# A change to a kernel

A Trainium2 kernel in raw Bass. Each change is traced through the code before it is run; then its result is given, and at the end why.

## The inputs

From the reference program:

~~~python
kernel_name = 'mk_conv_preact_d4_conv_nhwc64_r2_b68665'
~~~

The reference program's inputs, by name, type and shape:

~~~text
x: float32 [1, 256, 256, 32]
L0_conv_src_mask: int32 [1, 256]
L0_conv_norm_scale: float32 [32]
L0_conv_norm_bias: float32 [32]
L0_conv_Wl: float32 [32, 64]
L0_conv_bl: float32 [64]
L0_conv_Wr: float32 [32, 64]
L0_conv_br: float32 [64]
L0_conv_Wlg: float32 [32, 64]
L0_conv_blg: float32 [64]
L0_conv_Wrg: float32 [32, 64]
L0_conv_brg: float32 [64]
L0_conv_Wog: float32 [32, 64]
L0_conv_bog: float32 [64]
L0_conv_out_norm_scale: float32 [64]
L0_conv_out_norm_bias: float32 [64]
L0_conv_Wo: float32 [64, 32]
L0_conv_bo: float32 [32]
L1_conv_src_mask: int32 [1, 256]
L1_conv_norm_scale: float32 [32]
L1_conv_norm_bias: float32 [32]
L1_conv_Wl: float32 [32, 64]
L1_conv_bl: float32 [64]
L1_conv_Wr: float32 [32, 64]
L1_conv_br: float32 [64]
L1_conv_Wlg: float32 [32, 64]
L1_conv_blg: float32 [64]
L1_conv_Wrg: float32 [32, 64]
L1_conv_brg: float32 [64]
L1_conv_Wog: float32 [32, 64]
L1_conv_bog: float32 [64]
L1_conv_out_norm_scale: float32 [64]
L1_conv_out_norm_bias: float32 [64]
L1_conv_Wo: float32 [64, 32]
L1_conv_bo: float32 [32]
L2_conv_src_mask: int32 [1, 256]
L2_conv_norm_scale: float32 [32]
L2_conv_norm_bias: float32 [32]
L2_conv_Wl: float32 [32, 64]
L2_conv_bl: float32 [64]
L2_conv_Wr: float32 [32, 64]
L2_conv_br: float32 [64]
L2_conv_Wlg: float32 [32, 64]
L2_conv_blg: float32 [64]
L2_conv_Wrg: float32 [32, 64]
L2_conv_brg: float32 [64]
L2_conv_Wog: float32 [32, 64]
L2_conv_bog: float32 [64]
L2_conv_out_norm_scale: float32 [64]
L2_conv_out_norm_bias: float32 [64]
L2_conv_Wo: float32 [64, 32]
L2_conv_bo: float32 [32]
L3_conv_W_in: float32 [32, 128]
L3_conv_conv_w: float32 [64, 4]
L3_conv_conv_b: float32 [64]
L3_conv_W_x: float32 [64, 34]
L3_conv_W_dt: float32 [2, 64]
L3_conv_b_dt: float32 [64]
L3_conv_A_log: float32 [64, 16]
L3_conv_D_skip: float32 [64]
L3_conv_W_out: float32 [64, 32]
~~~

## The kernel

This version passes the check below. Parts that the changes do not touch are left out, as marked.

~~~python
from contextlib import ExitStack
import concourse.bass as bass
from concourse import mybir
P = 128
F32 = mybir.dt.float32
BF16 = mybir.dt.bfloat16
I32 = mybir.dt.int32
ALU = mybir.AluOpType
ACT = mybir.ActivationFunctionType
def mamba_layer(nc, shared, dt_dram, out):
    T, N = out.shape[2], out.shape[1]
    DM = 32
    D = 64
    TAPS = 4
    G = 4
    NG = N // G
    SUB = 2
# ... lines 18 to 20 left out
    DG = 8
    S = 2 * DG
# ... lines 23 to 25 left out
    LAG = 5
    AHEAD = 2
    DGS = (0, 4, 1, 5, 2, 6, 3, 7)
    POOL_U = (5, 10, 15)
    UB_RING = 2
    with ExitStack() as ctx:
        def sb(name, shape, dt=F32):
            return ctx.enter_context(nc.sbuf_tensor("m_" + name, shape, dt))
        def ps(name, shape, dt=F32):
            return ctx.enter_context(nc.psum_tensor("m_" + name, shape, dt))
# ... lines 36 to 51 stand in the diff
        dtx = [sb(f"dtx{i}", [P, W]) for i in range(2)]
        bs = [sb(f"bs{q}", [P, W]) for q in range(2)]
        cs = [sb(f"cs{q}", [P, W]) for q in range(2)]
        dtb = [sb(f"dtb{i}", [P, W]) for i in range(DTB_RING)]
        da = sb("da", [P, DA_RING, 2 * SUB, T])
        hs = sb("hs", [P, H_RING, W])
        ub = [sb(f"ub{i}", [P, W]) for i in range(UB_RING)]
        zeros = sb("zeros", [P, 2 * SUB])
        gated = sb("gated", [P, W])
        fin = sb("fin", [P, HALF])
# ... lines 62 to 114 stand in the diff
        (dt_spread, xg_ready, xg_first, dtx_ready,
         b_ready, da_ready, u_done, ub_ready, h_ready, hc_ready, hc_used,
         y_taken, y_gated, o_ready, fin_done, stored) = map(sem, names)
        misc_ready = [sem(f"misc_ready{i}") for i in range(2)]
        misc_used = [sem(f"misc_used{i}") for i in range(2)]
        dt_stored = [sem(f"dt_stored{i}") for i in range(2)]
        dtb_loaded = [sem(f"dtb_loaded{i}") for i in range(DTB_RING)]
# ... lines 122 to 205 left out
        with nc.Block() as block:
            @block.tensor
            def _(pe):
# ... lines 209 to 282 left out
                def steps(k, par, s, first, last):
                    if s == "drain":
                        late = range(S + 1 - LAG, S, 2)
# ... lines 286 to 327 left out
            def _(a):
# ... lines 329 to 336 left out
                def pre(k, par, op):
# ... lines 338 to 351 left out
                    elif op == "silu x":
                        for q in range(2):
                            a.wait_ge(misc_ready[q], use(k, "x") + 1)
                            nc.scalar.activation(act[par][:, half(q)], misc[q][:, :], ACT.Silu,
                                                 bias=conv_b).then_inc(misc_used[q], 1)
# ... lines 357 to 361 left out
                    elif op == "silu":
# ... lines 363 to 366 left out
                        for q in range(2):
                            a.wait_ge(misc_ready[q], use(k, "x") + 1)
                            nc.scalar.activation(act[par][:, half(q)], misc[q][:, :], ACT.Silu,
                                                 bias=conv_b).then_inc(misc_used[q], 1)
# ... lines 371 to 417 left out
                def decay(k, par, s, first):
# ... lines 419 to 430 left out
                    nc.scalar.activation(to[:, :, 1:T], rows, ACT.Exp, scale=a_neg[:, dg:dg + 1]).then_inc(da_ready, 1)
                def decays_of(s):
                    late = [s + 1] if (s + 1) % S in POOL_U else []
                    return late + ([s + AHEAD] if (s + AHEAD) % S not in POOL_U else [])
# ... lines 435 to 440 left out
                def post(k, par, op):
# ... lines 442 to 446 left out
                    nc.scalar.copy(fin[:, :], py[0 if k == CHUNKS - 1 else 1][:, :]).then_inc(fin_done, 1)
                schedule("scalar", pre, steps, post)
            @block.vector
            def _(v):
                def first_xg(q):
# ... lines 452 to 458 stand in the diff
                def first_dtx(q):
                    v.wait_ge(misc_used[q], use(0, "dt") + 1)
                    nc.vector.tensor_tensor(dtx[0][:, half(q)], dt[:, half(q)], act[0][:, half(q)], ALU.mult).then_inc(dtx_ready, 1)
                def pre(k, par, op):
                    if op in ("xg0", "xg1"):
                        first_xg(int(op[2]))
                    else:
                        first_dtx(int(op[3]))
                def steps(k, par, s, first, last):
                    g = S * k + s
                    q, dg = divmod(s, DG)
                    if dg == 0:
                        v.wait_ge(misc_used[0], use(k, f"bq{q}") + 1)
                        v.wait_ge(misc_used[1], use(k, f"bq{q}") + 1)
                    decays, products = da[:, s % DA_RING, :, :].rearrange("p r t -> p (r t)"), pb[s % 2][:, :]
                    if s in POOL_U:
                        j = pool_products(k, s)
                        v.wait_ge(ub_ready, j + 1)
                        decays, products = pb[s % 2][:, :], ub[j % UB_RING][:, :]
                    else:
                        j = dve_products(k, s)
                        v.wait_ge(b_ready, j + 1)
                        nc.vector.tensor_tensor(products, products, bs[q][:, :], ALU.mult).then_inc(u_done, 1)
                        v.wait_ge(u_done, j + 1)
                    v.wait_ge(da_ready, g + 1)
                    if not (first and s < H_RING):
                        v.wait_ge(hc_used, g - H_RING + 1)
                    nc.vector.tensor_tensor_scan(hs[:, g % H_RING, :], decays, products, 0.0, ALU.mult, ALU.add).then_inc(h_ready, 1)
                schedule("vector", pre, steps, None)
            @block.gpsimd
            def _(g_):
                def steps(k, par, s, first, last):
                    g = S * k + s
                    q, dg = divmod(s, DG)
                    if dg == 0:
                        g_.wait_ge(misc_used[0], use(k, f"cq{q}") + 1)
                        g_.wait_ge(misc_used[1], use(k, f"cq{q}") + 1)
                    g_.wait_ge(h_ready, g + 1)
                    nc.gpsimd.tensor_tensor(hs[:, g % H_RING, :], hs[:, g % H_RING, :], cs[q][:, :],
                                            ALU.mult).then_inc(hc_ready, 1)
                def gate(k, par, q):
                    g_.wait_ge(y_taken, 2 * k + q + 1)
                    g_.wait_ge(misc_used[q], use(k, "z") + 1)
                    nc.gpsimd.tensor_tensor(gated[:, half(q)], gated[:, half(q)], act[par][:, W + q * HALF:W + (q + 1) * HALF],
                                            ALU.mult).then_inc(y_gated, 1)
                def pre(k, par, op):
                    if op == "gate0":
                        return gate(k, par, 0)
                    if op[0] == "u":
                        j, q = pool_products(k, int(op[1:])), int(op[1:]) // DG
                        for n in range(2):
                            g_.wait_ge(misc_used[n], use(k, op) + 1)
                        nc.gpsimd.tensor_tensor(ub[j % UB_RING][:, :], ub[j % UB_RING][:, :], bs[q][:, :], ALU.mult).then_inc(ub_ready, 1)
                        return
                    q = int(op[3])
                    g_.wait_ge(misc_used[q], use(k, "dt") + 1)
                    nc.gpsimd.tensor_tensor(dtx[par][:, half(q)], dt[:, half(q)], act[par][:, half(q)], ALU.mult).then_inc(dtx_ready, 1)
                schedule("gpsimd", pre, steps, lambda k, par, op: gate(k, par, 1))
            @block.sync
            def _(sp):
                def steps(k, par, s, first, last):
                    g = S * k + s
                    q, i = divmod(s, DG)
                    if s == (2 if first else 0):
                        sp.wait_ge(dt_stored[par], stores_of(k, par))
                    if first and s < 2:
                        return
                    if not (first and s < DTB_RING):
                        sp.wait_ge(da_ready, g - DTB_RING + 1)
                    dg = DGS[i]
                    rows = dt_dram[par, q, DG * dg:DG * dg + DG, :, :].rearrange("d n c -> d (n c)")
                    sp.dma_start(dtb[s % DTB_RING][:, :],
                                 bass.AP(rows.tensor, rows.offset, [[0, P // DG], [W, DG], [1, W]])
                                 ).then_inc(dtb_loaded[s % DTB_RING], 16)
                def pre(k, par, op):
                    for q in range(2):
                        sp.wait_ge(misc_used[q], use(k, "dt") + 1)
                    if not early(k, 2):
                        sp.wait_ge(da_ready, S * (k - 1))
                    for n in range(2):
                        sp.dma_start(dt_dram[par, :, :, n, :].rearrange("q d c -> d q c"),
                                     dt[D * n:D * n + D, :].rearrange("d (q c) -> d q c", q=2)).then_inc(dt_stored[par], 16)
                def post(k, par, op):
                    sp.wait_ge(fin_done, k + 1)
                    for g in range(G):
                        sp.dma_start(out[:, SUB * k + g * NG:SUB * k + g * NG + SUB, :],
                                     fin[DM * g:DM * g + DM, :].rearrange("p (n t) -> p n t", n=SUB)).then_inc(stored, 16)
                schedule("sync", pre, steps, post)
                sp.wait_ge(stored, 16 * G * CHUNKS)
ROWS = COLS = 256
C = 32
HID = 64
# ... lines 551 to 554 left out
UNITS = 16
LAYERS = 3
# ... lines 557 to 559 left out
HC = 4
WIN_B = P - 2 * BAND
ROW_C = ROWS - 16
def triangle_layers(nc, w, scratch, x3, shared):
# ... lines 564 to 566 left out
    with ExitStack() as ctx:
        def sb(name, shape, dt=F32):
            return ctx.enter_context(nc.sbuf_tensor("t_" + name, shape, dt))
        def sem(name):
            return ctx.enter_context(nc.semaphore("t_" + name))
# ... lines 572 to 584 left out
        avg, center32, mean32, center64 = (sb(n, [P, P]) for n in ("avg", "center32", "mean32", "center64"))
# ... lines 586 to 593 left out
        stats = shared.stats
        bias, mean_var, group_dev, eps = (small[:, a:b] for a, b in ((0, 5), (5, 7), (7, 9), (9, 11)))
        gn_scale, gn_mean, norm_b = (small[:, i:i + 1] for i in (11, 12, 13))
        bank = [ctx.enter_context(nc.psum_tensor(f"t_bank{i}", [P, UNIT], F32)) for i in range(8)]
# ... lines 598 to 607 left out
        def x_unit(n):
            o = BAND + n * UNIT
            return xc[:, o:o + UNIT]
        def xn_unit(n):
            return xn[:, n * UNIT:(n + 1) * UNIT]
        def first_row(n, p):
            return P * (n // UNITS) + HID * p + 4 * (n % UNITS)
# ... lines 615 to 624 left out
        BLOCKS1 = [list(range(8 * b, 8 * b + 8)) for b in range(4)]
        BLOCKS3 = [list(range(a, b)) for a, b in ((0, 8), (8, 14), (14, 22), (22, 28), (28, 32))]
# ... lines 627 to 631 left out
        def plan():
# ... lines 633 to 650 left out
            at = 0
            for b, blk in enumerate(BLOCKS3):
                root = A3_STEP[blk[-1]] + (2 if blk[-1] < A3[-1] else 1)
                steps[root]["root3"].append(b)
                at = max(at, root)
                for n in blk[::2]:
                    steps[at + 1]["bc3"] += [n, n + 1]
                    at += 2 if at < 69 else 1
            per_step = [0] * 2 + [3] * 10 + [2]
            where = [s for k, s in zip(per_step, range(30, 43)) for _ in range(k)]
# ... lines 661 to 666 left out
        STEPS = plan()
        LOADS = [[] for _ in STEPS]
        for n in A3:
            LOADS[A3_STEP[n] - {14: 3, 15: 2}.get(n, 1)].append(n)
        tile_step = {t: s for s, st in enumerate(STEPS) for t in st["band"]}
        def band_bank(t):
            st = STEPS[tile_step[t]]
            j = st["band"].index(t)
            return ((1, 7, 0) if tile_step[t] >= LAST_C1 else (0, 7))[j] if tile_step[t] < A3_STEP[0] else (7, 2, 3)[j]
        def bc1_bank(n):
# ... lines 677 to 683 stand in the diff
            tiles, gates, late_gates, squares, blocks = 0, 0, 0, 0, 0
            release = {}
            last_tile, last_gate = {}, {}
            stores, loads = [0] * T_RING, [0] * T_RING
            win_loads, win_stores = [0] * W_RING, [0] * W_RING
# ... lines 689 to 692 left out
            def take_tile(key):
# ... lines 694 to 696 left out
                at[key] = slot
# ... lines 698 to 715 left out
            for l in range(LAYERS):
# ... lines 717 to 779 left out
                for q in range(TILES // 2):
                    slot = chunks % W_RING
                    chunks += 1
                    at[l, "chunk", q] = slot
# ... lines 784 to 788 left out
            return use, at, release
        use, at, release = numbering()
        last_chunk = TILES // 2 - 1
        full = [sem(f"full{i}") for i in range(8)]
        free = [sem(f"free{i}") for i in range(8)]
        tile_stored = [sem(f"tile_stored{i}") for i in range(T_RING)]
        tile_loaded = [sem(f"tile_loaded{i}") for i in range(T_RING)]
        win_loaded = [sem(f"win_loaded{i}") for i in range(W_RING)]
        win_stored = [sem(f"win_stored{i}") for i in range(W_RING)]
        x_loaded = [sem(f"x_loaded{i}") for i in range(4)]
# ... lines 799 to 808 stand in the diff
            (w_o, "w_o"), (vec32, "vec32"), (vec64, "vec64"), (mask_i, "mask_rows"), (mask_ki, "mask_cols"))
        ALL_W = 16 * len(layer_loads)
        L_STORES = LC_LOADS = 4
        CORNER_LOADS = 8
        def tile_free(eng, key):
# ... lines 814 to 817 left out
            if kind == "r":
                eng.wait_ge(tile_stored[at[before]], use[l, "stored", n, p])
            else:
                eng.wait_ge(full[2], use[l, "y1", n])
        X_GROUP = lambda n: 0 if n < 16 else 1 if n < 24 else 2 if n < 28 else 3
        def hand_over(eng, lo, hi, groups=range(COLS // HID), arrived=shared.x_in):
            for g in groups:
                eng.dma_start(shared.xm[C * g:C * g + C, lo:hi, :], x3[:, lo:hi, HID * g:HID * g + HID]
                              ).then_inc(arrived, 16)
        with nc.Block() as block:
            @block.sync
            def _(sp):
                for part in range(4):
                    o = 16 * COLS * part
                    sp.dma_start(xc[:, BAND + o:BAND + o + 16 * COLS], w["x_cm"][:, o:o + 16 * COLS]).then_inc(x_loaded[part], 16)
                def store_right(l, n):
                    for p in range(2):
                        sp.wait_ge(free[2 + p], use[l, "val", n, p])
# ... lines 836 to 838 left out
                def out_stored(l, q):
                    for slot in range(W_RING):
                        sp.wait_ge(win_stored[slot], use[l, "outs", q][slot])
# ... lines 842 to 870 left out
                def store_x(n):
                    sp.wait_ge(x_done, 2 * UNITS * (LAYERS - 1) + n + 1)
                    for g in range(4):
                        row = first_row(n, g // 2) + (g % 2 ^ n % 2)
                        sp.dma_start(x3[:, row:row + 3:2, :],
                                     x_unit(n)[C * g:C * g + C, :].rearrange("c (r k) -> c r k", r=2)).then_inc(x_stored[X_GROUP(n)], 16)
                for l in range(LAYERS):
                    if l > 0:
                        sp.wait_ge(full[3], use[l - 1, "y2", 2 * UNITS - 1])
                        sp.wait_ge(free[3], use[l - 1, "y2", 2 * UNITS - 1])
                    for dst, name in layer_loads:
                        sp.dma_start(dst[tuple(slice(None) for _ in dst.shape)], w[f"l{l}_{name}"]).then_inc(w_loaded, 16)
                    for s, st in enumerate(STEPS):
# ... lines 884 to 890 left out
                        if l == LAYERS - 1:
                            if s == 61:
                                t = TILES - 1
                                sp.wait_ge(full[band_bank(t)], use[l, "band", t])
                                for dst, name in shared.weights:
# ... lines 896 to 901 stand in the diff
            def _(pe):
                def wait_bank(b, key):
                    if use[key] > 1:
                        pe.wait_ge(free[b], use[key] - 1)
                def prepare(l):
                    pe.wait_ge(stat_done, 2 * l + 1)
                    wait_bank(0, (l, "mean"))
                    nc.tensor.matmul(bank[0][:, 0:1], avg[:, :], mean_var[:, 0:1], start=True, stop=True).then_inc(full[0], 1)
                    pe.wait_ge(stat_done, 2 * l + 2)
                    wait_bank(1, (l, "dev"))
                    nc.tensor.matmul(bank[1][:, 0:1], avg[:, :], group_dev[:, 1:2], start=True, stop=True).then_inc(full[1], 1)
# ... lines 913 to 915 left out
                def bias_columns(l):
                    pe.wait_ge(w_loaded, ALL_W * (l + 1))
                    wait_bank(3, (l, "bias"))
# ... lines 919 to 1012 left out
                for l in range(LAYERS):
                    prepare(l)
                    for s, st in enumerate(STEPS):
# ... lines 1016 to 1053 left out
                        for n in st["y1"]:
                            wait_bank(2, (l, "y1", n))
# ... lines 1056 to 1059 left out
                        for n in st["y1"]:
                            output(2, n, w_o, [tile[:, at[l, "v", n, p], :] for p in range(2)]).then_inc(full[2], 1)
                        for n in st["y2"]:
                            output(3, n, w_ob, [gate_slot(at[l, "open", n, p]) for p in range(2)]).then_inc(full[3], 1)
# ... lines 1064 to 1075 left out
                        for n in st["v1"]:
                            b, i = in_block1[n]
                            cg = 32 * (i % 4)
                            if i == 0:
                                first_square(l, "root1", b)
                            if n % 4 == 0:
                                pe.wait_ge(sq1_done, 2 * UNITS * l + n + 4)
                            nc.tensor.matmul(bank[6][cg:cg + 32, :], var1[:, i // 4, :], sq[:, at[l, "sq1", n] % SQ_RING, :],
# ... lines 1084 to 1089 stand in the diff
                    a.dma_start(dst[tuple(slice(None) for _ in dst.shape)], w[name]).then_inc(consts, 16)
                LOGS, SIGS = "natural_log_exp_and_others", "sigmoid_and_others"
                loaded_set = [None]
                def tables(name):
                    if loaded_set[0] != name:
                        a.preload_act_table_set(name)
                        loaded_set[0] = name
                def norm_root(l):
                    tables(LOGS)
                    a.wait_ge(full[1], use[l, "dev"])
                    if l == 0:
                        a.wait_ge(zeroed, 1)
                    nc.scalar.activation(gn_scale[:, :], bank[1][:, 0:1], ACT.Ln, bias=eps[:, 0:1]).then_inc(free[1], 1)
                    a.wait_ge(free[1], use[l, "dev"])
                    nc.scalar.activation(gn_scale[:, :], gn_scale[:, :], ACT.Exp, scale=-0.5).then_inc(gn_rs, 1)
                last_bc = {}
                for l in range(LAYERS):
                    for kind, bc, blocks, bc_bank in (("root1", "bc1", BLOCKS1, bc1_bank), ("root3", "bc3", BLOCKS3, bc3_bank)):
                        for b, blk in enumerate(blocks):
                            last_bc[use[l, kind, b][0]] = bc_bank(blk[-1]), use[l, bc, blk[-1]]
                def root(l, kind, b, rows):
# ... lines 1111 to 1116 left out
                    nc.scalar.activation(rstd[0:rows, k % 2, :], bank[6][0:rows, :], ACT.Ln, bias=eps[0:rows, 1:2]).then_inc(log_done, 1)
                    a.wait_ge(log_done, k)
                    nc.scalar.activation(rstd[0:rows, k % 2, :], rstd[0:rows, k % 2, :], ACT.Exp, scale=-0.5).then_inc(rstd_done, 1)
# ... lines 1120 to 1159 left out
                for l in range(LAYERS):
                    norm_root(l)
                    a.wait_ge(free[2], use[l, "shift"])
                    for st in STEPS:
# ... lines 1164 to 1167 left out
                        for n in st["a1"]:
                            a.wait_ge(full[n % 2], use[l, "c1", n])
                            if l > 0:
                                a.wait_ge(x_done, 2 * UNITS * (l - 1) + n + 1)
                            nc.scalar.activation(xn_unit(n), bank[n % 2][:, :], ACT.Identity, bias=norm_b[:, 0:1]).then_inc(free[n % 2], 1)
# ... lines 1173 to 1181 left out
                        for n in st["a3"]:
# ... lines 1183 to 1185 left out
                            for p in range(2):
                                q = at[l, "sq3", n, p]
# ... lines 1188 to 1190 left out
                        for n in st["y1"]:
# ... lines 1192 to 1196 left out
                        for n in st["gate1"]:
                            tables(SIGS)
                            for p in range(2):
                                key = (l, "sig", n, p)
                                a.wait_ge(full[4 + p], use[l, "gate", n, p])
                                gate_free(key)
                                nc.scalar.activation(gate[:, at[key], :], bank[4 + p][:, :], ACT.Sigmoid, bias=bias[:, 3:4]).then_inc(free[4 + p], 1)
# ... lines 1204 to 1215 stand in the diff
                nc.vector.memset(xc[:, BAND + 2 * HALFROWS * COLS:], 0.0)
                nc.vector.memset(eps[:, 0:1], 1e-5)
                nc.vector.memset(eps[:, 1:2], 1e-6).then_inc(zeroed, 1)
                for part in range(4):
                    v.wait_ge(x_loaded[part], 16)
                    for n in range(8 * part, 8 * part + 8):
                        m = nc.vector.bn_stats(stats[:, n, :], x_unit(n))
                m.then_inc(gn_mid, 1)
                def prepare(l):
                    v.wait_ge(gn_mid, l + 1)
                    nc.vector.bn_aggr(mean_var[:, :], stats[:, :, :]).then_inc(stat_done, 1)
                    v.wait_ge(full[0], use[l, "mean"])
                    v.wait_ge(stat_done, 2 * l + 1)
                    nc.vector.tensor_copy(gn_mean[:, :], bank[0][:, 0:1]).then_inc(gn_out, 1)
                    nc.vector.tensor_tensor(group_dev[:, 0:1], bank[0][:, 0:1], mean_var[:, 0:1], ALU.subtract).then_inc(free[0], 1)
                    v.wait_ge(free[0], use[l, "mean"])
                    nc.vector.scalar_tensor_tensor(group_dev[:, 1:2], group_dev[:, 0:1], group_dev[:, 0:1],
                                                   mean_var[:, 1:2], ALU.mult, ALU.add).then_inc(stat_done, 1)
                    v.wait_ge(consts, 16 * len(const_loads))
                    v.wait_ge(gn_rs, l + 1)
                    nc.vector.tensor_scalar(norm_w[:, :], center32[:, :], gn_scale[:, 0:1], None, ALU.mult).then_inc(gn_out, 1)
                    v.wait_ge(full[2], use[l, "shift"])
                    nc.vector.tensor_scalar(norm_b[:, :], bank[2][:, 0:1], -1.0, None, ALU.mult).then_inc(free[2], 1)
                def scale_weights(l):
                    v.wait_ge(w_loaded, ALL_W * (l + 1))
                    v.wait_ge(full[3], use[l, "bias"])
                    nc.vector.tensor_tensor(bias[:, :], bank[3][:, 0:5], vec64[:, 0:5], ALU.add).then_inc(free[3], 1)
                    v.wait_ge(free[3], use[l, "bias"])
# ... lines 1244 to 1247 left out
                    nc.vector.tensor_scalar(w_ob[:, :], w_o[:, :], vec64[:, 6:7], None, ALU.mult).then_inc(mask_done, 1)
                    v.wait_ge(mask_done, l + 1)
                    nc.vector.tensor_scalar(w_o[:, :], w_o[:, :], vec64[:, 5:6], None, ALU.mult).then_inc(w_scaled, 1)
                def left_side(l, part):
                    for w_ in range(2) if part == 1 else ():
                        v.wait_ge(lroot_done, 2 * l + w_ + 1)
                        nc.vector.tensor_tensor(xd[:, w_, :], xd[:, w_, :], sd[:, w_, :], ALU.mult).then_inc(lnorm_done, 1)
                    for p in range(2) if part in (2, 3) else ():
# ... lines 1256 to 1258 left out
                        for odd in range(2):
                            o = P // 2 * w_ + HALFROWS * odd + HALFROWS // 2 * p
                            pick = lambda t: t.rearrange("p (a b r) -> p a b r", b=2, r=2 * TAPS_B)[:, :, odd, :]
                            m = nc.vector.scalar_tensor_tensor(
                                left[:, o:o + HALFROWS // 2, :].rearrange("p (a r) d -> p a (r d)", r=2), pick(bank[2 + p][:, 0:DIAG]),
                                bias[:, 0:1], pick(sl[:, p, :]), ALU.add, ALU.mult)
# ... lines 1265 to 1270 left out
                    for again in range(2):
                        nc.vector.tensor_tensor(l4, l4, mask_rows[:, :, BAND:BAND + 1].to_broadcast(
                            [P, P, TAPS_B]), ALU.mult).then_inc(l_masked, 1)
                        v.wait_ge(l_masked, 3 * l + 1 + again)
                    nc.vector.tensor_tensor(l4, l4, mask_rows, ALU.mult).then_inc(l_masked, 1)
                def normalize(l, n):
# ... lines 1277 to 1282 stand in the diff
                    v.wait_ge(full[b], use[l, "band", t])
                    if j == 0 and use[l, "out", q] > 16:
                        v.wait_ge(win_stored[slot], use[l, "out", q] - 16)
                    nc.vector.tensor_tensor(vwin[:, slot, UNIT * j:UNIT * j + UNIT].rearrange("p (h k) -> p h k", k=COLS),
                                            bank[b][:, :].rearrange("p (h k) -> p h k", k=COLS),
                                            mask_k[:, :].unsqueeze(1).to_broadcast([P, 2, COLS]), ALU.mult).then_inc(free[b], 1)
                for l in range(LAYERS):
                    prepare(l)
                    for s, st in enumerate(STEPS):
                        for n in st["bc1"] if s >= LAST_C1 else ():
                            normalize(l, n)
                        for _ in st["weights"]:
                            scale_weights(l)
                        for part in st["left"]:
                            left_side(l, part)
                        for n in st["bc3"]:
                            b = bc3_bank(n)
# ... lines 1300 to 1305 stand in the diff
                                                           ALU.add, ALU.add).then_inc(free[3], 1)
                        split = 1
                        for t in st["band"][:split]:
                            band(l, t)
                        for n in st["a3"]:
                            for p in range(2):
                                slot = at[l, "v", n, p]
                                v.wait_ge(sq3_done, 4 * UNITS * l + 2 * n + p + 1)
                                v.wait_ge(free[4 + p], use[l, "og", n, p])
                                nc.vector.tensor_tensor(tile[:, slot, :], bank[p][:, :], gate_slot(at[l, "open", n, p]),
                                                        ALU.mult).then_inc(free[p], 1)
                        for n in st["val1"]:
                            for p in range(2):
# ... lines 1319 to 1321 left out
                                tile_free(v, key)
                                nc.vector.scalar_tensor_tensor(tile[:, at[key], :], bank[2 + p][:, :], bias[:, 1:2],
                                                               gate[:, at[l, "sig", n, p], :], ALU.add, ALU.mult).then_inc(free[2 + p], 1)
                        for n in st["bc1"] if s < LAST_C1 else ():
# ... lines 1326 to 1336 stand in the diff
                    for slot in range(T_RING):
                        if use[l, "stores", n][slot]:
                            g_.wait_ge(tile_stored[slot], use[l, "stores", n][slot])
                def load_window(l, q):
                    slot = at[l, "chunk", q]
                    if q == 0:
                        right_stored(l, UNITS - 1)
                    if q == 16:
                        right_stored(l, 2 * UNITS - 1)
                    if q >= W_RING:
                        t = 2 * (q - W_RING) + 1
                        g_.wait_ge(full[band_bank(t)], use[l, "band", t])
                    if q < 32:
                        w_, hc = divmod(q, 16)
                        row = w_ * WIN_B
                        g_.dma_start(rwin[:, slot, :], r_dram[row:row + P, HC * hc:HC * hc + HC, :].rearrange("j h k -> j (h k)")
# ... lines 1353 to 1357 left out
                def store_left(l):
                    g_.wait_ge(free[7], use[l, "lt", 2])
                    for w_ in range(2):
                        for odd in range(2):
                            o = HALFROWS * (2 * w_ + odd)
                            g_.dma_start(bass.AP(left_dram.tensor, left_dram.offset + (P * w_ + 4 * odd) * LEFT,
                                                 [[8 * LEFT, 16], [2 * LEFT, 2], [1, 2 * LEFT]]),
                                         left_t[o:o + HALFROWS, :, :, :].rearrange("p e d h -> p (e d h)")).then_inc(l_stored, 16)
                def load_left(l):
                    g_.wait_ge(l_stored, 16 * L_STORES * (l + 1))
# ... lines 1368 to 1381 left out
                def build_left(l, q):
                    slot = at[l, "chunk", q]
                    w_, hc = divmod(q, 16)
                    if q == 0:
                        g_.wait_ge(lc_loaded, 16 * LC_LOADS * (l + 1))
                        g_.wait_ge(consts, 16 * len(const_loads))
                    if q >= W_RING:
                        t = 2 * (q - W_RING) + 1
                        g_.wait_ge(full[band_bank(t)], use[l, "band", t])
                    if q == 32:
                        g_.wait_ge(corner_loaded, 16 * CORNER_LOADS * (l + 1))
                    if q < 32:
                        nc.gpsimd.tensor_tensor(lwin[:, slot, :].rearrange("p (h m c) -> p h m c", h=HC, c=TAPS_B),
                                                band_mask[:, :].rearrange("p (m c) -> p m c", c=TAPS_B).unsqueeze(1).to_broadcast(
                                                    [P, HC, 15, TAPS_B]),
                                                lc[:, w_, :, HC * hc:HC * hc + HC].rearrange("p c h -> p h c").unsqueeze(2).to_broadcast(
                                                    [P, HC, 15, TAPS_B]), ALU.mult).then_inc(l_built, 1)
                    else:
                        nc.gpsimd.tensor_tensor(lwin[:, slot, :].rearrange("p (e m) -> p e m", e=HC)[:, :, BAND:BAND + P].rearrange(
                                                    "p e (h i) -> p e h i", h=8),
                                                block_mask[:, :].rearrange("p (h i) -> p h i", h=8).unsqueeze(1).to_broadcast([P, HC, 8, 16]),
                                                corner[:, :, HC * (q - 32):HC * (q - 32) + HC].rearrange("p i e -> p e i").unsqueeze(2).to_broadcast(
                                                    [P, HC, 8, 16]), ALU.mult).then_inc(l_built, 1)
                for l in range(LAYERS):
                    for s, st in enumerate(STEPS):
                        for n in st["a1"]:
                            q = at[l, "sq1", n]
                            g_.wait_ge(free[n % 2], use[l, "c1", n])
                            if q >= SQ_RING:
                                g_.wait_ge(var_done, q - SQ_RING + 1)
                            nc.gpsimd.tensor_tensor(sq[:, q % SQ_RING, :], xn_unit(n), xn_unit(n), ALU.mult).then_inc(sq1_done, 1)
                        for n in st["bc3"]:
                            g_.wait_ge(free[bc3_bank(n)], use[l, "bc3", n])
                            nc.gpsimd.tensor_tensor(x_unit(n), x_unit(n), xn_unit(n), ALU.add).then_inc(x_done, 1)
                            if l == LAYERS - 1 and 18 <= n < 26:
                                if n == 18:
# ... lines 1418 to 1426 stand in the diff
                                build_left(l, t // 2)
                        if s == 16:
                            store_left(l)
                        if s == 19:
# ... lines 1431 to 1433 left out
def _layout(f):
    import numpy as np
    def zeros(*s):
        return np.zeros(s, np.float32)
    def two_blocks(t):
        r, c = t.shape
        b = zeros(2 * r, 2 * c)
# ... lines 1441 to 1484 left out
    W_in, conv_w, W_x = f["L3_conv_W_in"], f["L3_conv_conv_w"], f["L3_conv_W_x"]
    w_in, w_z, taps = zeros(P, P), zeros(P, P), zeros(P, 2, P)
# ... lines 1487 to 1494 left out
    wx_dt, w_dt, w_bc, w_out, w_skip = zeros(4, P), zeros(4, P), zeros(P, 2, P), zeros(P, 64), zeros(P, P)
    for n in range(2):
        wx_dt[2 * n:2 * n + 2, 64 * n:64 * n + 64] = W_x[:, 0:2].T
        w_dt[2 * n:2 * n + 2, 64 * n:64 * n + 64] = f["L3_conv_W_dt"]
        for b in range(2):
            w_bc[64 * n:64 * n + 64, b, :] = np.repeat(W_x[:, 2 + 16 * b:18 + 16 * b], 8, axis=1)
        w_out[64 * n:64 * n + 64, 32 * n:32 * n + 32] = f["L3_conv_W_out"]
    np.fill_diagonal(w_skip, np.tile(f["L3_conv_D_skip"], 2))
    a["wx_dt"], a["w_dt"], a["w_bc"], a["w_out"], a["w_skip"] = wx_dt, w_dt, w_bc, w_out, w_skip
    a["vecs"] = np.tile(np.stack([f["L3_conv_conv_b"], f["L3_conv_b_dt"]], 1), (2, 1))
    a["a_log"] = f["L3_conv_A_log"].reshape(8, 8, 16).transpose(2, 1, 0).reshape(P, 8)
    a["eye"] = np.eye(P, dtype=np.float32)
    spread = zeros(2, 8, 8, 8, 16, 8)
    for g in range(8):
        for d in range(8):
            spread[:, g, d, g, :, d] = 1
    a["spread"] = spread.reshape(P, 8, P)
    a["gather"] = spread[0].reshape(64, 8, P).transpose(2, 1, 0)[:, 0:4, 0:32]
    return {n: np.ascontiguousarray(t) for n, t in a.items()}
class Shared:
    def __init__(self, nc, ctx):
        self.big = ctx.enter_context(nc.sbuf_tensor("big", [P, ROWS * COLS // 4], F32))
        self.late = ctx.enter_context(nc.sbuf_tensor("late", [P, 3 * HC * COLS], F32))
# ... lines 1518 to 1524 stand in the diff
                                   ("w_skip", P, (P,)), ("vecs", P, (2,)), ("a_log", P, (8,)), ("spread", P, (8, P)),
                                   ("gather", P, (4, C)), ("eye", P, (P,))):
            size = shape[0] * (shape[1] if len(shape) > 1 else 1)
# ... lines 1528 to 1533 stand in the diff
        triangle_layers(nc, w, scratch, x3, shared)
        nc.all_engine_barrier()
        mamba_layer(nc, shared, dt_dram, out)
def kernel(**inputs):
# ... lines 1538 to 1544 left out
    left_dram = nc.dram_tensor("left_factor", (ROWS, 2 * TAPS_B, HID), F32, kind="Internal").ap()
    corner_dram = nc.dram_tensor("corner_out", (16, HID, COLS), F32, kind="Internal").ap()
    r_dram = nc.dram_tensor("right_factor", (ROWS, HID, COLS), F32, kind="Internal").ap()
    v_dram = nc.dram_tensor("band_out", (ROWS, HID, COLS), F32, kind="Internal").ap()
    x3 = nc.dram_tensor("x_layer3", (C, ROWS, COLS), F32, kind="Internal").ap()
    out = nc.dram_tensor("out_cm", (C, COLS, ROWS), F32, kind="ExternalOutput").ap()
# ... lines 1551 to 1554 left out
~~~

## The check

Each version is built for the chip and then run in the instruction-level simulator with its race detector on. The run must end, and the outputs must be finite and agree with the reference within bounds. A version can fail by a data race, a semaphore race, a deadlock, NaN or inf, wrong values, a read of memory that it has not written, or a refusal by the build. The simulator fills memory that was never written with NaN and refuses most reads of bytes that still belong to an earlier tile. The race detector takes semaphore waits and drains, with what follows from them, as order. Queue order serves between TensorE's matmuls and transposes, except in the row-tile case below; on another engine it does not order a compute instruction's write after an earlier compute instruction's read, whatever the distance. It also counts as data races, when nothing orders them, two engines on one PSUM bank and 32-partition quadrant, reads included; two matmuls from different row tiles of one tiling mode into one bank and quadrant; and two Pool instructions in which different Q7 cores both read or both write the same 16 partitions, the cores being counted from each operand's start partition. A wait on an engine's compute instruction covers its earlier compute instructions. Most reads of SBUF or PSUM bytes last written under another tensor's name are refused, padding included.

## Change 1, to the kernel above

~~~diff
--- before.py
+++ after.py
@@ -36,16 +36,10 @@
         def sem(name):
             return ctx.enter_context(nc.semaphore("m_" + name))
         xm = shared.xm
-        eps = sb("eps", [P, 1])
-        mean_var = sb("mean_var", [P, 2])
-        group_dev = sb("group_dev", [P, 2])
-        gn_scale = sb("gn_scale", [P, 1])
-        gn_bias = sb("gn_bias", [P, 1])
-        (avg, w_in, conv_w, w_z, wx_dt, w_dt, w_bc, w_out, w_skip, vecs, a_log, spread, gather, eye) = (t for t, _ in shared.weights)
-        w_conv = sb("w_conv", [P, TAPS // 2, P])
-        w_dt2 = sb("w_dt2", [P, P])
+        gn_scale, gn_bias, w_conv, w_dt2, a_neg = shared.gn_scale, shared.gn_bias, shared.w_conv, shared.w_dt2, shared.a_neg
+        w_z, w_bc, w_out, w_skip, vecs, spread, gather, eye = (
+            shared.by_name[n] for n in ("w_z", "w_bc", "w_out", "w_skip", "vecs", "spread", "gather", "eye"))
         conv_b, b_dt = (vecs[:, i:i + 1] for i in range(2))
-        a_neg = sb("a_neg", [P, DG])
         xg = [sb(f"xg{i}", [P, 2, SUB, TAPS - 1 + T]) for i in range(2)]
         act = [sb(f"act{i}", [P, 2 * W]) for i in range(2)]
         dt = sb("dt", [P, W])
@@ -62,53 +56,13 @@
         pb = [ps(f"pb{i}", [P, W]) for i in range(2)]
         misc = [ps(f"misc{i}", [P, HALF]) for i in range(2)]
         py = [ps(f"py{q}", [P, HALF]) for q in range(2)]
-        zeroed, stat_done, avg_done, gn_log, gn_ready = (
-            sem(n) for n in ("zeroed", "stat_done", "avg_done", "gn_log", "gn_ready"))
-        wdt_ready, wdt_copied, a_exp, a_ready = (sem(n) for n in ("wdt_ready", "wdt_copied", "a_exp", "a_ready"))
-        w_ready = shared.w_in
-        ALL_W = 16 * len(shared.weights)
         with nc.Block() as block:
-            @block.scalar
-            def _(a):
-                a.wait_ge(w_ready, ALL_W)
-                nc.scalar.activation(a_neg[:, :], a_log[:, :], ACT.Exp).then_inc(a_exp, 1)
-                a.wait_ge(avg_done, 2)
-                a.wait_ge(zeroed, 1)
-                nc.scalar.activation(gn_scale[:, :], misc[0][:, 1:2], ACT.Ln, bias=eps[:, 0:1]).then_inc(gn_log, 1)
-                a.wait_ge(gn_log, 1)
-                nc.scalar.activation(gn_scale[:, :], gn_scale[:, :], ACT.Exp, scale=-0.5).then_inc(gn_ready, 1)
-                a.wait_ge(wdt_ready, 1)
-                nc.scalar.copy(w_dt2[:, :], misc[1][:, 0:P]).then_inc(wdt_copied, 1)
-            @block.tensor
-            def _(pe):
-                pe.wait_ge(w_ready, ALL_W)
-                nc.tensor.matmul(misc[1][:, 0:P], wx_dt[:, :], w_dt[:, :], start=True, stop=True).then_inc(wdt_ready, 1)
-                pe.wait_ge(stat_done, 1)
-                nc.tensor.matmul(misc[0][:, 0:1], avg[:, :], mean_var[:, 0:1], start=True, stop=True).then_inc(avg_done, 1)
-                pe.wait_ge(stat_done, 2)
-                nc.tensor.matmul(misc[0][:, 1:2], avg[:, :], group_dev[:, 1:2], start=True, stop=True).then_inc(avg_done, 1)
             @block.vector
             def _(v):
-                nc.vector.memset(eps[:, :], 1e-5).then_inc(zeroed, 1)
                 for i in range(2):
                     nc.vector.memset(xg[i][:, :, :, 0:TAPS - 1], 0.0)
                 nc.vector.memset(da[:, :, :, 0:1], 0.0)
-                nc.vector.memset(zeros[:, :], 0.0).then_inc(zeroed, 1)
-                v.wait_ge(w_ready, ALL_W)
-                for t in range(TAPS // 2):
-                    nc.vector.tensor_tensor(w_conv[:, t, :], w_in[:, :], conv_w[:, t, :], ALU.mult)
-                v.wait_ge(a_exp, 1)
-                nc.vector.tensor_scalar(a_neg[:, :], a_neg[:, :], -1.0, None, ALU.mult).then_inc(a_ready, 1)
-                nc.vector.bn_aggr(mean_var[:, :], shared.stats[:, :, :]).then_inc(stat_done, 1)
-                v.wait_ge(avg_done, 1)
-                v.wait_ge(stat_done, 1)
-                nc.vector.tensor_tensor(group_dev[:, 0:1], misc[0][:, 0:1], mean_var[:, 0:1], ALU.subtract).then_inc(a_ready, 1)
-                v.wait_ge(a_ready, 2)
-                nc.vector.scalar_tensor_tensor(group_dev[:, 1:2], group_dev[:, 0:1], group_dev[:, 0:1],
-                                               mean_var[:, 1:2], ALU.mult, ALU.add).then_inc(stat_done, 1)
-                v.wait_ge(gn_ready, 1)
-                nc.vector.scalar_tensor_tensor(gn_bias[:, :], misc[0][:, 0:1], -1.0, gn_scale[:, :],
-                                               ALU.mult, ALU.mult).then_inc(gn_ready, 1)
+                nc.vector.memset(zeros[:, :], 0.0)
         names = ("dt_spread", "xg_ready", "xg_first", "dtx_ready",
                  "b_ready", "da_ready", "u_done", "ub_ready", "h_ready", "hc_ready", "hc_used",
                  "y_taken", "y_gated", "o_ready", "fin_done", "stored")
@@ -452,7 +406,6 @@
                     if q == 0:
                         v.wait_ge(shared.x_in, shared.X_LOADS)
                         v.wait_ge(shared.x_in_pool, shared.X_LOADS_POOL)
-                        v.wait_ge(gn_ready, 2)
                     rows = slice(2 * DM * q, 2 * DM * q + 2 * DM)
                     nc.vector.tensor_scalar(xg[0][P // 2:P, q, :, 1:1 + T], xm[rows, :, 0:SUB].rearrange("p t n -> p n t"),
                                             gn_scale[rows, 0:1], gn_bias[rows, 0:1], ALU.mult, ALU.add).then_inc(xg_first, 1)
@@ -677,7 +630,7 @@
             return (7, 0)[n % 2]
         LAST_C1 = 31
         def bc3_bank(n):
-            return (7, 3)[n % 2] if n < 28 else (7, 1, 4, 5)[n - 28]
+            return (7, 3)[n % 2] if n < 26 else (4, 5, 7, 0, 1, 4)[n - 26]
         def numbering():
             filled = [0] * 8
             use, at = {}, {}
@@ -799,10 +752,12 @@
         x_stored = [sem(f"x_stored{i}") for i in range(4)]
         names = ("consts", "zeroed", "w_loaded", "stat_done", "gn_rs", "gn_mid", "gn_out",
                  "w_scaled", "mask_done", "bias_done", "sq1_done", "sq3_done", "var_done", "log_done", "rstd_done", "x_done",
-                 "lroot_done", "lnorm_done", "l_masked", "l_stored", "lc_loaded", "corner_loaded", "l_built")
+                 "lroot_done", "lnorm_done", "l_masked", "l_stored", "lc_loaded", "corner_loaded", "l_built",
+                 "wdt_ready", "avg_done", "a_exp", "dev_done", "end_log", "end_root")
         (consts, zeroed, w_loaded, stat_done, gn_rs, gn_mid, gn_out,
          w_scaled, mask_done, bias_done, sq1_done, sq3_done, var_done, log_done, rstd_done, x_done,
-         lroot_done, lnorm_done, l_masked, l_stored, lc_loaded, corner_loaded, l_built) = map(sem, names)
+         lroot_done, lnorm_done, l_masked, l_stored, lc_loaded, corner_loaded, l_built,
+         wdt_ready, avg_done, a_exp, dev_done, end_log, end_root) = map(sem, names)
         const_loads = ((avg, "avg"), (center32, "center32"), (mean32, "mean32"), (center64, "center64"),
                        (ident, "ident"), (block_mask, "block_mask"), (band_mask, "band_mask"), (var1, "var1"), (var3, "var3"), (sel1, "sel1"), (sel3, "sel3"))
         layer_loads = tuple((mats[n], n) for n in TRI_W) + (
@@ -896,6 +851,9 @@
                                     sp.dma_start(dst[tuple(slice(None) for _ in dst.shape)], w[name]).then_inc(shared.w_in, 16)
                             for n in st["bc3"]:
                                 store_x(n)
+                sp.wait_ge(x_stored[2], 16 * 4 * 4)
+                hand_over(sp, first_row(24, 0), first_row(28, 0))
+                hand_over(sp, first_row(24, 1), first_row(28, 1))
                 sp.wait_ge(x_stored[3], 16 * 4 * 4)
                 hand_over(sp, first_row(28, 0), first_row(16, 1))
             @block.tensor
@@ -1084,6 +1042,15 @@
                                              start=(i < 4), stop=True, skip_group_check=True).then_inc(var_done, 1)
                         for t in st["band"][split:]:
                             band(l, t)
+                pe.wait_ge(shared.w_in, 16 * len(shared.weights))
+                pe.wait_ge(free[2], use[LAYERS - 1, "y1", 2 * UNITS - 1])
+                nc.tensor.matmul(bank[2][:, 0:P], shared.by_name["wx_dt"][:, :], shared.by_name["w_dt"][:, :],
+                                 start=True, stop=True).then_inc(wdt_ready, 1)
+                pe.wait_ge(log_done, LAYERS * (len(BLOCKS1) + len(BLOCKS3)))
+                pe.wait_ge(stat_done, 2 * LAYERS + 1)
+                nc.tensor.matmul(bank[6][:, 0:1], avg[:, :], mean_var[:, 0:1], start=True, stop=True).then_inc(avg_done, 1)
+                pe.wait_ge(stat_done, 2 * LAYERS + 2)
+                nc.tensor.matmul(bank[6][:, 1:2], avg[:, :], group_dev[:, 1:2], start=True, stop=True).then_inc(avg_done, 1)
             @block.scalar
             def _(a):
                 for dst, name in const_loads:
@@ -1204,12 +1171,20 @@
                         for n in st["y1"]:
                             if n + 1 >= LATE:
                                 take_y1(l, n)
-                a.wait_ge(x_stored[2], 16 * 4 * 4)
-                hand_over(a, first_row(24, 0), first_row(28, 0))
+                tables(LOGS)
+                a.wait_ge(shared.w_in, 16 * len(shared.weights))
+                nc.scalar.activation(shared.a_neg, shared.by_name["a_log"][:, :], ACT.Exp).then_inc(a_exp, 1)
+                a.wait_ge(wdt_ready, 1)
+                nc.scalar.copy(shared.w_dt2, bank[2][:, 0:P])
                 a.wait_ge(x_stored[1], 16 * 4 * 8)
+                hand_over(a, P, first_row(24, 0))
                 hand_over(a, first_row(16, 1), first_row(24, 1))
+                a.wait_ge(avg_done, 2)
+                nc.scalar.activation(shared.gn_scale, bank[6][:, 1:2], ACT.Ln, bias=eps[:, 0:1]).then_inc(end_log, 1)
+                a.wait_ge(end_log, 1)
+                nc.scalar.activation(shared.gn_scale, shared.gn_scale, ACT.Exp, scale=-0.5).then_inc(end_root, 1)
                 a.wait_ge(x_stored[3], 16 * 4 * 4)
-                hand_over(a, first_row(24, 1), ROWS)
+                hand_over(a, first_row(28, 1), ROWS)
             @block.vector
             def _(v):
                 nc.vector.memset(xc[:, 0:BAND], 0.0)
@@ -1277,6 +1252,11 @@
                     b = bc1_bank(n)
                     v.wait_ge(full[b], use[l, "bc1", n])
                     nc.vector.tensor_tensor(xn_unit(n), xn_unit(n), bank[b][:, :], ALU.mult).then_inc(free[b], 1)
+                def unit_stats(l, n):
+                    v.wait_ge(x_done, 2 * UNITS * l + n + 1)
+                    m = nc.vector.bn_stats(stats[:, n, :], x_unit(n))
+                    if n == 2 * UNITS - 1:
+                        m.then_inc(gn_mid, 1)
                 def band(l, t):
                     q, j = divmod(t, 2)
                     b, slot = band_bank(t), at[l, "chunk", q]
@@ -1300,6 +1280,8 @@
                             v.wait_ge(full[b], use[l, "bc3", n])
                             v.wait_ge(free[2], use[l, "y1", n])
                             nc.vector.tensor_tensor(xn_unit(n), xn_unit(n), bank[b][:, :], ALU.mult).then_inc(free[b], 1)
+                        for n in STEPS[s - 1]["bc3"] if s else ():
+                            unit_stats(l, n)
                         for n in st["y2"]:
                             v.wait_ge(full[3], use[l, "y2", n])
                             nc.vector.scalar_tensor_tensor(x_unit(n), bank[3][:, :], vec32[:, 2:3], x_unit(n),
@@ -1326,11 +1308,24 @@
                             normalize(l, n)
                         for t in st["band"][split:]:
                             band(l, t)
-                        for n in (STEPS[s - 1]["bc3"] if s else []) + (st["bc3"] if s == len(STEPS) - 1 else []):
-                            v.wait_ge(x_done, 2 * UNITS * l + n + 1)
-                            m = nc.vector.bn_stats(stats[:, n, :], x_unit(n))
-                            if n == 2 * UNITS - 1:
-                                m.then_inc(gn_mid, 1)
+                    for n in STEPS[-1]["bc3"]:
+                        unit_stats(l, n)
+                v.wait_ge(shared.w_in, 16 * len(shared.weights))
+                late_w = shared.by_name
+                for t in range(2):
+                    nc.vector.tensor_tensor(shared.w_conv[:, t, :], late_w["w_in"][:, :], late_w["conv_w"][:, t, :], ALU.mult)
+                v.wait_ge(a_exp, 1)
+                nc.vector.tensor_scalar(shared.a_neg, shared.a_neg, -1.0, None, ALU.mult)
+                v.wait_ge(gn_mid, LAYERS + 1)
+                nc.vector.bn_aggr(mean_var[:, :], stats[:, :, :]).then_inc(stat_done, 1)
+                v.wait_ge(avg_done, 1)
+                v.wait_ge(stat_done, 2 * LAYERS + 1)
+                nc.vector.tensor_tensor(group_dev[:, 0:1], bank[6][:, 0:1], mean_var[:, 0:1], ALU.subtract).then_inc(dev_done, 1)
+                v.wait_ge(dev_done, 1)
+                nc.vector.scalar_tensor_tensor(group_dev[:, 1:2], group_dev[:, 0:1], group_dev[:, 0:1],
+                                               mean_var[:, 1:2], ALU.mult, ALU.add).then_inc(stat_done, 1)
+                v.wait_ge(end_root, 1)
+                nc.vector.scalar_tensor_tensor(shared.gn_bias, bank[6][:, 0:1], -1.0, shared.gn_scale, ALU.mult, ALU.mult)
             @block.gpsimd
             def _(g_):
                 def right_stored(l, n):
@@ -1418,9 +1413,6 @@
                                     g_.wait_ge(x_stored[0], 16 * 4 * UNITS)
                                 half_, g = divmod(n - 18, 4)
                                 hand_over(g_, HID * half_, HID * half_ + HID, (g,), shared.x_in_pool)
-                            if l == LAYERS - 1 and n in (26, 27):
-                                g_.wait_ge(x_stored[1], 16 * 4 * 8)
-                                hand_over(g_, P, first_row(24, 0), (2 * n - 52, 2 * n - 51), shared.x_in_pool)
                         for t in STEPS[s + 2]["band"] if s + 2 < len(STEPS) else ():
                             if t % 2 == 0:
                                 load_window(l, t // 2)
@@ -1518,7 +1510,7 @@
         self.stats = ctx.enter_context(nc.sbuf_tensor("stats", [P, 2 * UNITS, 6], F32))
         self.xm = self.big[:, :].rearrange("p (t n) -> p t n", t=ROWS)
         self.x_in, self.x_in_pool, self.w_in = (ctx.enter_context(nc.semaphore(n)) for n in ("x_in", "x_in_pool", "w_in"))
-        self.X_LOADS, self.X_LOADS_POOL = 16 * 4 * (1 + 3), 16 * 4 * (2 + 1)
+        self.X_LOADS, self.X_LOADS_POOL = 16 * 4 * (3 + 3), 16 * 4 * 2
         self.weights, at = [], 0
         for name, parts, shape in (("avg", P, (P,)), ("w_in", P, (P,)), ("conv_w", P, (2, P)), ("w_z", P, (P,)),
                                    ("wx_dt", 4, (P,)), ("w_dt", 4, (P,)), ("w_bc", P, (2, P)), ("w_out", P, (2 * C,)),
@@ -1528,6 +1520,11 @@
             t = self.late[0:parts, at:at + size]
             self.weights.append((t if len(shape) == 1 else t.rearrange("p (a b) -> p a b", a=shape[0]), name))
             at += size
+        self.by_name = {name: t for t, name in self.weights}
+        self.w_conv = self.late[:, at:at + 2 * P].rearrange("p (t m) -> p t m", t=2)
+        self.w_dt2 = self.late[:, at + 2 * P:at + 3 * P]
+        self.a_neg = self.late[:, at + 3 * P:at + 3 * P + 8]
+        self.gn_scale, self.gn_bias = (self.late[:, at + 3 * P + 8 + i:at + 3 * P + 9 + i] for i in range(2))
 def layers(nc, w, scratch, x3, dt_dram, out):
     with ExitStack() as ctx:
         shared = Shared(nc, ctx)
~~~

### Trace

Step 1, the hunks in order.
- Mamba head: `gn_scale, gn_bias, w_conv, w_dt2, a_neg` come from `shared`; private tensors go.
- Mamba first block: its scalar and tensor parts go; vector keeps memsets.
- `first_xg`: `gn_ready` wait goes.
- `bc3_bank`: n from 26 uses banks 4, 5, 7, 0, 1, 4.
- Six semaphores are added.
- SP tail: two hand-overs after `x_stored[2]`.
- PE tail: matmuls into banks 2 and 6.
- Scalar tail: a_neg, w_dt2, gn_scale, and reordered hand-overs.
- Vector: `unit_stats` moves earlier, and a tail is added.
- Pool: the hand-over at n 26, 27 goes.
- `X_LOADS` changes; views of `late` are added.

Step 2, space in `late`. The weights sum to 128+128+256+128+128+128+256+64+128+2+8+1024+128+128 = 2634 floats. w_conv 256, w_dt2 128, a_neg 8 and two columns bring 3028, against 3·4·256 = 3072. It fits.

Step 3, can the new writes to `late` meet older users? SP issues the weight loads only after `sp.wait_ge(full[band_bank(t)], use[l, "band", t])` for the last tile. The scalar and vector tails both wait for `shared.w_in` in full. The earlier band reads are behind that. Which windows live in `late` is left out, but the loads themselves already rely on the same point. The avg matmuls use the triangle's own `avg`, loaded from the same `w["avg"]`.

Step 4, counts. `stat_done` rises by 2 a layer, so 7 and 8 are the new values, and PE waits for 2·3+1 and 2·3+2. `gn_mid` gets one at the start and one per layer: 4 = LAYERS + 1. `log_done` reaches 3·(4+5) = 27. These agree.

Step 5, bank 6. Does PE write column 1 while vector reads column 0? PE waits for `stat_done` 8, incremented after `dev_done`, so the read is over. Scalar reads column 1 after `avg_done` 2; vector's gn_bias read waits for `end_root`. Each pair is ordered. Bank 2 is taken after `free[2]` of the last y1, then read by scalar after `wdt_ready`.

Step 6, deletions in mamba. a_neg, w_dt2 and gn_bias end without an increment, but the block ends and `nc.all_engine_barrier()` stand between them and their readers. The Trainium skill does not say what that barrier emits; the earlier w_conv, also written without an increment, crossed only a block end.

Step 7, x3 read coverage. `first_row`: (24,0)=160, (28,0)=176, (16,1)=192, (24,1)=224, (28,1)=240. Pool covers 0–128, scalar 128–160, 192–224, 240–256, SP 160–176, 224–240, 176–192. Every row is covered once. SP and scalar each issue three calls of four DMAs: 16·4·6; Pool has eight DMAs: 16·4·2. As sources, rows 128–160 and 192–224 belong to units 16–23, group 1, and the wait of 16·4·8 on `x_stored[1]` is right for them.

Step 8, the destination side. `xm` is `big` viewed as 256 rows of 64 floats, 16384 floats in all. xn holds 32 units of 512 floats, also 16384; its definition is left out. Does `big` hold xn? Pool's rows 0–128 cover floats 0–8191, units 0–15 of such an xn, and start after `x_stored[0]`, i.e. units 0–15 finished. The old scalar code waited for `x_stored[2]` before `x_stored[1]`, which the source rows of its second call alone did not need. Both facts suit xn lying in `big`; the size fits exactly. Then row r lies in xn unit r // 8.

Step 9, each destination under that layout.
- Scalar 128–160: units 16–19. `x_stored[1]` follows x_done for 16–23. Ordered.
- SP 160–192 and 224–240: units 20–23, 28, 29. SP has already passed `store_x(31)`, which waits `x_done` for 31, so all Pool adds are over. Ordered.
- Scalar 240–256: units 30, 31, after `x_stored[3]`. Ordered.
- Scalar 192–224: units 24–27, issued after `x_stored[1]` only. Units 24–27 are read by Pool in `tensor_tensor(x_unit(n), x_unit(n), xn_unit(n), ALU.add)`, with x_done as the mark.

Step 10, does another wait on scalar order that last call? Before, `a.wait_ge(x_stored[2], 16 * 4 * 4)` came first on the same queue and implied x_done for 24–27. That wait moved to SP. What remains is `wdt_ready`. PE reaches it after its loop, thus after bc3 matmul 31. Under the new map, 31 goes to bank 4, last used by bc3 26, so it implies vector's multiply of unit 26, `then_inc(free[b], 1)`. Pool's add of unit 26 comes after that free, and nothing in this chain waits for it. Vector's multiply of 27 is not implied by bank 4 either.

Step 11, through vector's order? In a step the bc3 multiplies come before `unit_stats` of the previous step. So the multiply of 26 implies only stats of pairs at least two bc3 steps back, at most unit 23 if pairs follow one another. The x_done values above 24 are not reached by it. `free[2]` of y1 31 concerns the xn input side, before normalisation. `shared.w_in` was issued at step 61. `take_y1` and the last root on scalar also precede the bc3 products of their own units. The printed lines show no edge from the adds of 24–27 to the DMA into rows 192–224.

Step 12, remaining places. `unit_stats` before y2 in a step reads units whose x_done is already waited for, and Pool's add must already follow y2 for that unit, so the new place changes no sum. The bc3 banks 4, 5, 0, 1 go through `use`/`free` numbering by bank, with the PE wait lines left out. Tables: `tables(LOGS)` precedes Exp and Ln.

Step 13, weighing. The counts, space, bank 6 chain and cycle of waits look sound, and no deadlock appears. The weak spot is `hand_over(a, first_row(16, 1), first_row(24, 1))`, whose destination appears to be xn units 24–27 with Pool's reads of 26 and 27 unordered against it. The doubt is the unseen placement of xn. The forecast is a data race found by the detector.

Verdict before the run: it fails with a data race (chance of passing: 24 in 100).

### Result

The version failed with a data race.

~~~text
RaceCondition: Single-core race (core 0)
WRITE(big) without proper synchronization with prior op READ(big) which is Pool instruction #452, but this WRITE is only synchronized with Pool instructions through #450. The current op is SDMA packets on HWDGE queue of Activation (qActDynamicHW) engines 0,1,2,3,4,5,6,7,8,9,10,11,12,13,14,15 (#15 on engine 0).
Prior Instruction I-14125 :  PL TensorTensor wait:S[t_free4]>=206 out=[dt.float32@t_xc_set+13316:[[16392, 128], [1, 512]]] in=[dt.float32@t_xc_set+13316:[[16392, 128], [1, 512]], dt.float32@big_set+13312:[[16384, 128], [1, 512]]] op=AluOpType.add  update:S[t_x_done]++1
Current Instruction I-10217 : ACT DMACopy out=[dt.float32@big_set+12288:[[16384, 32], [64, 32], [1, 64]]] in=[dt.float32@x_layer3_set+49152:[[65536, 32], [256, 32], [1, 64]]] queue=qActDynamicHW mode=Copy oob_is_err=True cce_op=AluOpType.bypass single_packet=False ant_dge_precooked=True  update:S[x_in]+=16
~~~

## Trying a fix

Steps 9 and 10 found it. The write at `big`+12288 is row 192 (12288/64) of `hand_over(a, first_row(16, 1), first_row(24, 1))`; the Pool read at 13312 is `xn_unit(26)` (13312/512). Scalar needs the `x_stored[2]` wait moved to SP, placed before this call only.

~~~diff
--- before.py
+++ after.py
@@ -1179,4 +1179,5 @@
                 a.wait_ge(x_stored[1], 16 * 4 * 8)
                 hand_over(a, P, first_row(24, 0))
+                a.wait_ge(x_stored[2], 16 * 4 * 4)
                 hand_over(a, first_row(16, 1), first_row(24, 1))
                 a.wait_ge(avg_done, 2)
~~~

Group 2 is units 24 to 27 with four DMAs each, so 16 * 4 * 4 is its full count. Its last stores follow `x_done` for 27, hence Pool's adds over the four overwritten units. SP issues those stores in its loop and waits for nothing in the scalar tail, so no cycle arises. `X_LOADS` keeps its count. What remains is a fault hidden behind this one, in the bank 6 chain or in the second kernel's use of `late`. Chance of passing: 86 in 100.

The patched version passed the check.

The run confirms that the race is gone and that no later fault shows in the simulator; the patched version was not run on a chip. The wait cures the race but adds more order than needed: it also holds rows 192–224 until the group 2 stores land, though their source is group 1. For the race, a wait for `x_done` of unit 27 would have been enough. The move of rows 160–176 and 224–240 to SP stays.

## Why change 1 failed

The deciding rule, that order must come from a semaphore wait or a drain, is the check's; the Trainium skill's page on the architecture says that engines synchronize only through semaphores. Before the change, `store_x` waited for `x_done` of units 24–27, and scalar waited for those stores ahead of this call. On a chip the engines run independently, so the DMA could overwrite xn before Pool reads it and spoil x; not run there.

The trace in hindsight. Steps 8 to 10 decided it. Recounted: 2634 and 3028 of 3072 floats, `log_done` 27, `gn_mid` 4, `stat_done` 7 and 8, 6·4 and 8 DMAs; all hold.

A side remark is false: step 6 says that the earlier w_conv crossed only a block end, but vector's `bn_aggr` incremented `stat_done` after those writes and PE waited for it in the same block, which covers them. The outcome did not turn on it.

Placement of xn was inferred from left-out lines; the message settles it by naming `big_set`. Step 11's "at most unit 23" rested on an assumed spacing of bc3 steps; the message shows that unit 26 was unordered and that the write was synchronized with Pool through #450. The stats of 25, and so its add, were reached, and the adds left unordered start at 26. Step 3 rested on which windows share `late`. The patched version passed, so the check found no second fault there.

To carry over. When a wait moves to another queue, list every later instruction of the old queue it also ordered; for a DMA, check the earlier reads and writes of the destination buffer as well as the readiness of its source.
